# A change to a kernel

A Trainium2 kernel in raw Bass. Each change is traced through the code before it is run; then its result is given, and at the end why.

## The inputs

From the reference program:

~~~python
kernel_name = 'mk_cond_resid_d1_seqx_r4_ac04f9'
~~~

The reference program's inputs, by name, type and shape:

~~~text
x: float32 [32, 64, 1024]
cond_512: float32 [32, 128]
L0_cond_weights: float32 [4, 64, 64, 3]
L0_cond_biases: float32 [4, 64]
L0_cond_mod_w: float32 [4, 64, 128]
L0_cond_mod_b: float32 [4, 64]
~~~

## The kernel

This version passes the check below. Parts that the changes do not touch are left out, as marked.

~~~python
from contextlib import ExitStack
import concourse.bass as bass
from concourse import mybir
F32 = mybir.dt.float32
ACT = mybir.ActivationFunctionType
ALU = mybir.AluOpType
AX_X = mybir.AxisListType.X
# ... lines 8 to 15 stand in the diff
    STYLE = cond.shape[1]
    PAIRS = B // 2
    SCALE2 = 1.0 / (C * K * K)
    SCALE = float(SCALE2 ** 0.5)
    EPS = 1e-8
    BP = B + 2
    NR, NF, NH = 3, 5, 7
    EDGE = 3
    XW = L + 6
    NO, NE = 258, 259
    NM = 255
    BASE = 508
    NX, NO_T, NW = 4, 4, 3
    ctx = ExitStack()
    with ctx:
        def sb(name, shape, dt=F32):
            return ctx.enter_context(nc.sbuf_tensor(name, shape, dt))
        def ps(name, shape):
            return ctx.enter_context(nc.psum_tensor(name, shape, F32))
        def sem(name):
            return ctx.enter_context(nc.semaphore(name))
        def bufs(make, name, n, *a):
            return [make(f"{name}{s}", *a) for s in range(n)]
        ident = sb("ident", [P, P])
# ... lines 40 to 55 stand in the diff
        da = sb("da", [P, LAYERS, B])
# ... lines 57 to 70 stand in the diff
        o_st = sb("o_st", [P, 3, C])
        xe = sb("xe", [C, 2, B, 8])
        xse = sb("xse", [C, 2, B, 8])
        x0e = sb("x0e", [P, 2, B, 7])
        ye = sb("ye", [P, 2, B, 6])
        ze = sb("ze", [P, 2, B, 5])
        yc = sb("yc", [P, B])
        zc = sb("zc", [P, B])
        oc = sb("oc", [P, B])
        oe = sb("oe", [C, B, 2, EDGE])
# ... lines 81 to 87 stand in the diff
        t_sb = bufs(sb, "t_sb", 2, [P, 2, NM])
        r_sb = bufs(sb, "r_sb", 2, [P, 2, 2, NM])
        ot = bufs(sb, "ot", NO_T, [P, L])
        p_m2 = ps("p_m2", [P, 2, 512])
        p_m13 = ps("p_m13", [P, 2, 2, 256])
        p_lo = ps("p_lo", [P, 2, 512])
        p_le = ps("p_le", [P, 2, 512])
        p_R, p_H, p_Ho = p_lo, p_le[:, 0], p_le[:, 1]
        padded = sem("padded")
        zeroed = sem("zeroed")
        ident_made = sem("ident_made")
        w_loaded = sem("w_loaded")
        mw_loaded = sem("mw_loaded")
        cond_loaded = sem("cond_loaded")
        mb_loaded = sem("mb_loaded")
# ... lines 103 to 115 stand in the diff
        sqrt_done = sem("sqrt_done")
        w0s_made = sem("w0s_made")
        lo_done = sem("lo_done")
        le_done = sem("le_done")
        uo_made = sem("uo_made")
        ud_made = sem("ud_made")
        A_made = sem("A_made")
        R_done = sem("R_done")
        R_evac = sem("R_evac")
        H_done = sem("H_done")
        H_evac = sem("H_evac")
# ... lines 127 to 132 stand in the diff
        r_made = sem("r_made")
        out_made = sem("out_made")
        edge_put = sem("edge_put")
        stored = bufs(sem, "stored", NO_T)
# ... lines 137 to 142 stand in the diff
            return pvec[:, v, p:p + 1]
        block = ctx.enter_context(nc.Block())
        @block.gpsimd
        def _(pool):
            pool.memset(ident[:], 0.0).then_inc(zeroed, 1)
# ... lines 148 to 181 stand in the diff
                ends = ot[p % NO_T][:]
                ends = bass.AP(ends.tensor, ends.offset, [list(ends.ap[0]), [L - EDGE, 2], [1, EDGE]])
                pool.tensor_copy(ends, oep[:, p]).then_inc(edge_put, 1)
# ... lines 185 to 194 stand in the diff
                sp.dma_start(xin[p % NX][:, 1:1 + L], x[2 * p:2 * p + 2].rearrange("a c l -> (a c) l"))\
                    .then_inc(x_loaded[p % NX], 16)
            def place_H(p):
                w = Hw[p % NW]
                sp.wait_ge(H_sums, p + 1)
                sp.wait_ge(H_evac, p + 1)
                sp.dma_start(w[C:P, 1], w[0:C, 0]).then_inc(H_placed[p % NW], 16)
                sp.dma_start(w[0:C, 1], w[C:P, 0]).then_inc(H_placed[p % NW], 16)
            def store(p):
                sp.wait_ge(out_made, 2 * (p + 1))
                sp.wait_ge(edge_put, p + 1)
# ... lines 206 to 219 stand in the diff
                    load(p + 4)
                if p + 2 < PAIRS:
                    place_H(p + 2)
                store(p)
            for s in range(NO_T):
# ... lines 225 to 273 stand in the diff
                    for s in range(2):
                        rows = slice(s * C, (s + 1) * C)
                        for h in range(2):
                            i0 = h * BASE + first + k
                            ins = pe.matmul(bank[h * C:(h + 1) * C, s, 0:n], w0s[p % 2][rows, k, :],
                                            xin[p % NX][rows, i0:i0 + 2 * n - 1:2], start=(k == 0),
                                            stop=(k == K - 1), skip_group_check=True)
                ins.then_inc(done, 1)
# ... lines 282 to 307 stand in the diff
            def compose_H(p):
# ... lines 309 to 315 stand in the diff
                                        R_sb[s][0:C, 0:NR].rearrange("p a c -> p (a c)"), start=(c == 0),
                                        stop=(c == NF - 1), skip_group_check=True)
                        if c < NF - 1:
                            pe.matmul(p_Ho[s * C:(s + 1) * C, (c + 1) * C:(c + NR) * C], F_st[C:P, c, :],
                                      R_sb[s][C:P, 0:NR - 1].rearrange("p a c -> p (a c)"), start=(c == 0),
                                      stop=(c == NF - 2), skip_group_check=True)
                ins.then_inc(H_done, 1)
            def tap(p, h, s, blk):
                return Hw[p % NW][h * C:(h + 1) * C, 0 if h == s else 1, blk, :]
            def product(p, bank, j, blocks):
                for k, blk in enumerate(blocks):
# ... lines 327 to 381 stand in the diff
                for h in range(2):
# ... lines 383 to 394 stand in the diff
                                        xse[:, side, :, k:k + 6], start=(k == 0), stop=(k == K - 1),
                                        skip_group_check=True)
                ins.then_inc(put["x0e"], 1)
            def edge_y():
                pe.wait_ge(made["x0e"], 1)
                pe.wait_ge(made["y_st"], 1)
# ... lines 401 to 404 left out
                ins.then_inc(put["ye"], 1)
            def edge_z():
                pe.wait_ge(made["ye"], 1)
# ... lines 408 to 410 left out
                ins.then_inc(put["ze"], 1)
            def edge_out():
                pe.wait_ge(made["ze"], 1)
                for k in range(3):
                    for side in range(2):
                        ins = pe.matmul(p_e[side * C:(side + 1) * C, 0:B * EDGE], o_st[:, k, :],
# ... lines 417 to 467 stand in the diff
            def make_A(p):
                wait(act, R_done, p)
                act.activation(A_sb[:, 0:K], G_mv[:], ACT.Copy, scale=pcol(W_E2, p)).then_inc(A_made, 1)
            def evac_R(p):
                act.wait_ge(R_done, p + 1)
                wait(act, H_done, p)
                for s in range(2):
                    act.activation(R_sb[s][:], p_R[:, s, 0:NR * C].rearrange("p (a c) -> p a c", c=C),
                                   ACT.Copy, scale=col(V_E1, p * 2 + s)).then_inc(R_evac, 1)
# ... lines 477 to 491 stand in the diff
                act.activation(t_sb[p % 2][:], p_m2[:, :, 0:NM], ACT.Identity, scale=pcol(W_D3, p), bias=pcol(W_C, p))\
                   .then_inc(t_made, 1)
# ... lines 494 to 532 stand in the diff
                    evac_odd(p + 1)
                if p + 2 < PAIRS:
                    scale_w0(p + 2)
                if p == 0:
                    act.wait_ge(made["c"], 2)
# ... lines 538 to 545 left out
        def _(dve):
            n_step = [0]
            last = [None]
            def step(ins, name=None):
                if name:
                    ins.then_inc(made[name], 1)
# ... lines 552 to 556 left out
            def then():
                dve.wait_ge(*last[0])
            def tt(o, a, b, op, name=None):
                step(dve.tensor_tensor(o, a, b, op), name)
            def ts(o, a, s1, s2=None, op0=ALU.mult, op1=ALU.bypass, name=None):
                if s2 is None:
                    step(dve.tensor_scalar(o, a, s1, None, op0), name)
                else:
                    step(dve.tensor_scalar(o, a, s1, s2, op0, op1), name)
            def stt(o, a, s1, b, op0, op1, name=None):
                step(dve.scalar_tensor_tensor(out=o, in0=a, scalar=s1, in1=b, op0=op0, op1=op1), name)
            for b in range(NX):
                dve.memset(xin[b][:, 0:1], 0.0)
# ... lines 570 to 608 stand in the diff
                dve.wait_ge(t_made, p + 1)
                wait(dve, out_made, 2 * (p - 1))
                xs = xin[p % NX][:, EDGE + 1:]
                xs = bass.AP(xs.tensor, xs.offset, [list(xs.ap[0]), [BASE, 2], [2, NM], [1, 2]])
                dve.tensor_tensor(r_sb[p % 2][:].rearrange("p h a m -> p h m a"), xs,
                                  t_sb[p % 2][:].unsqueeze(3).to_broadcast([P, 2, NM, 2]), ALU.add).then_inc(r_made, 1)
            def finish(p):
                dve.wait_ge(m13_done, p + 1)
                dve.wait_ge(r_made, p + 1)
                wait(dve, stored[p % NO_T], 16 * (p // NO_T))
                for h in range(2):
                    n0 = EDGE + h * BASE
                    o = ot[p % NO_T][:, n0 + 2 * h:n0 + 2 * NM].rearrange("p (m a) -> p a m", a=2)
                    dve.scalar_tensor_tensor(out=o, in0=p_m13[:, h, :, h:NM], scalar=pcol(W_D3, p),
# ... lines 623 to 677 stand in the diff
                    tt(d[side], src(side, width), bc(scale, rows, width), ALU.mult)
                then()
                for side in range(2):
                    stt(d[side], bc(offset, rows, width), times, d[side], ALU.mult, ALU.add,
                        name if side and name else None)
            def one_after_the_other(side, width):
# ... lines 684 to 686 left out
            def edge_x0():
                dve.wait_ge(put["x0e"], 1)
                edge(x0e[0:C], one_below_the_other, lo, 6, V_A0, V_B0, None)
                then()
                ts(x0e[C:P, :, :, 0:6], x0e[0:C, :, :, 1:7], 1.0, name="x0e")
            def edge_y():
                dve.wait_ge(put["ye"], 1)
# ... lines 694 to 697 left out
            def edge_z():
                dve.wait_ge(put["ze"], 1)
                edge(ze, one_after_the_other, all_, 4, V_E2, V_SB2, "ze")
            def edge_out():
                dve.wait_ge(put["oe"], 1)
                for op in range(3):
                    for side in range(2):
                        d = oe[:, :, side, :]
                        if op == 0:
                            tt(d, one_below_the_other(side, EDGE), bc(V_D3, lo, EDGE), ALU.mult)
                        elif op == 1:
                            ts(d, d, bias[0:C, 3:4], op0=ALU.add)
                        else:
                            first = 4 if side else 1
                            tt(d, d, xe[:, side, :, first:first + EDGE], ALU.add, "oe" if side else None)
# ... lines 713 to 731 stand in the diff
    import numpy as _np
    import concourse.bacc as _bacc
    from concourse import mybir as _mybir
# ... lines 735 to 746 left out
~~~

## The check

Each version is built for the chip and then run in the instruction-level simulator with its race detector on. The run must end, and the outputs must be finite and agree with the reference within bounds. A version can fail by a data race, a semaphore race, a deadlock, NaN or inf, wrong values, a read of memory that it has not written, or a refusal by the build. The simulator fills memory that was never written with NaN and refuses most reads of bytes that still belong to an earlier tile.

## Change 1, to the kernel above

~~~diff
--- before.py
+++ after.py
@@ -8,8 +8,8 @@
 P = 128
 BLUR = (1, 3, 3, 1)
 BLURS = (1, 6, 15, 20, 15, 6, 1)
-V_S0, V_A0, V_B0, V_E1, V_E2, V_D3, V_SB1, V_SB2, NVEC = range(9)
-W_S0, W_D3, W_C, W_E2, NPV = range(5)
+V_A0, V_B0, V_E1, V_E2, V_D3, V_SB1, V_SB2, NVEC = range(8)
+W_S0, W_D3, W_C, W_E2, W_A0, NPV = range(6)
 def modulated_conv_kernel(nc, x, cond, weights, biases, mod_w, mod_b, out):
     B, C, L = x.shape
     LAYERS, _, _, K = weights.shape
@@ -40,16 +40,15 @@
         wn = sb("wn", [C, LAYERS, C, K])
         mwn = sb("mwn", [P, 2, STYLE])
         cn = sb("cn", [B, STYLE])
-        bn = sb("bn", [LAYERS, 2, C])
         biases2 = sb("biases2", [P, 2, LAYERS])
         mbias, bias = biases2[:, 0], biases2[:, 1]
-        mwT = sb("mwT", [P, LAYERS, 2, C])
+        mwT = sb("mwT", [P, LAYERS, C])
         cT = sb("cT", [P, B])
         style = sb("style", [P, LAYERS, B])
         style2 = sb("style2", [P, LAYERS, B])
         wsq = sb("wsq", [C, LAYERS, C, K])
         wsum = sb("wsum", [C, LAYERS, C])
-        wsumT = sb("wsumT", [C, LAYERS, 2, C])
+        wsumT = sb("wsumT", [P, LAYERS, C])
         dt_ = sb("dt_", [P, LAYERS, B])
         dq = sb("dq", [P, LAYERS, B])
         dr = sb("dr", [P, LAYERS, B])
@@ -57,14 +56,15 @@
         dm = sb("dm", [P, LAYERS, B])
         vec = sb("vec", [P, NVEC, BP])
         pvec = sb("pvec", [P, NPV, PAIRS])
-        coef = sb("coef", [C, len(BLURS) + len(BLUR), 1])
-        prod = sb("prod", [C, K, len(BLURS), C])
-        blur1 = sb("blur1", [C, 2 * NF, C])
-        blur = sb("blur", [C, 2, 6, C])
+        cid2 = sb("cid2", [C, 12, C])
+        cid1 = sb("cid1", [C, 8, C])
+        coef = sb("coef", [C, len(BLUR), 1])
+        prod = sb("prod", [C, K, len(BLUR), C])
         F_st = sb("F_st", [P, NF, C])
         V_st = sb("V_st", [P, K, C])
         G_mv = sb("G_mv", [P, K, C])
         w0T = sb("w0T", [P, K, C])
+        w2T = sb("w2T", [P, K, C])
         sqrt_warm = sb("sqrt_warm", [P, 1])
         y_st = sb("y_st", [P, 6, C])
         z_st = sb("z_st", [P, 3, P])
@@ -81,7 +81,7 @@
         oep = sb("oep", [P, PAIRS, 2, EDGE])
         xin = bufs(sb, "xin", NX, [P, XW])
         w0s = bufs(sb, "w0s", 2, [P, K, C])
-        u = [bufs(sb, f"u{s}_", 2, [P, 3, 260]) for s in range(2)]
+        u = bufs(sb, "u", 2, [P, 2, 3, 260])
         A_sb = sb("A_sb", [P, K + 1, C])
         R_sb = bufs(sb, "R_sb", 2, [P, NR, C])
         Hw = bufs(sb, "Hw", NW, [P, 2, NH + 3, C])
@@ -103,13 +103,12 @@
         b_loaded = sem("b_loaded")
         e_loaded = sem("e_loaded")
         x_loaded = bufs(sem, "x_loaded", NX)
-        put = {n: sem(f"put_{n}") for n in ("styleT", "w0T", "w2T", "wsumT", "mbias", "bias", "style", "demod",
+        put = {n: sem(f"put_{n}") for n in ("styleT", "w0T", "w2T", "wsumT", "style", "demod",
                                             "GT", "FT", "oT", "x0e", "ye", "ze", "oe", "yc", "zc", "oc")}
         coef_made = sem("coef_made")
         blur_step = sem("blur_step")
-        blurred = {n: sem(f"blurred_{n}") for n in ("1_twice", "3", "1")}
         copied = {n: sem(f"copied_{n}") for n in ("styleT", "wsumT", "w0T", "G_mv", "V_st", "F_st", "w2T", "o_st")}
-        made = {n: sem(f"made_{n}") for n in ("wsum", "style2", "dt", "s0", "bias", "vec", "y_st", "D3",
+        made = {n: sem(f"made_{n}") for n in ("cid", "wsum", "style2", "dt", "s0", "e2", "e1", "a0", "vec", "y_st", "z_st",
                                               "zc", "xse", "x0e", "ye", "ze", "yc", "c", "oe", "oep")}
         dve_step = sem("dve_step")
         act_step = sem("act_step")
@@ -127,6 +126,7 @@
         H_added = sem("H_added")
         H_sums = sem("H_sums")
         H_placed = bufs(sem, "H_placed", NW)
+        H_crossed = sem("H_crossed")
         m2_done = sem("m2_done")
         m13_done = sem("m13_done")
         t_made = sem("t_made")
@@ -137,6 +137,8 @@
         def wait(eng, s, value):
             if value > 0:
                 eng.wait_ge(s, value)
+        def placed(p):
+            return p // NW + (p % NW > 0)
         def col(v, n):
             return vec[:, v, n:n + 1]
         def pcol(v, p):
@@ -148,34 +150,34 @@
             pool.wait_ge(zeroed, 1)
             pool.affine_select(out=ident[:], in_=ident[:], compare_op=ALU.not_equal, fill=1.0, base=0,
                                pattern=[[-1, P]], channel_multiplier=1).then_inc(ident_made, 1)
-            for j, v in enumerate(BLURS + BLUR):
-                pool.memset(coef[:, j], float(v)).then_inc(coef_made, 1)
-            for t in (blur1, blur, z_st, xe, x0e, ye, ze):
+            for t in (cid2, cid1, z_st, xe, x0e, ye, ze, y_st):
                 pool.memset(t[:], 0.0).then_inc(zeroed, 1)
-            pool.wait_ge(zeroed, 8)
+            for j, v in enumerate(BLUR):
+                pool.memset(coef[:, j], v / 4).then_inc(coef_made, 1)
+            pool.wait_ge(made["s0"], 1)
+            pool.wait_ge(e_loaded, 32)
+            for side in range(2):
+                pool.tensor_tensor(xse[:, side], xe[:, side],
+                                   style[0:C, 0, :].unsqueeze(2).to_broadcast([C, B, 8]), ALU.mult)\
+                    .then_inc(made["xse"], 1)
+            pool.wait_ge(zeroed, 9)
+            pool.wait_ge(copied["w2T"], 1)
+            for dst, src in ((z_st[C:P, 0, 0:C], w2T[C:P, 0]), (z_st[0:C, 1, 0:C], w2T[0:C, 1]),
+                             (z_st[0:C, 1, C:P], w2T[0:C, 0]), (z_st[C:P, 1, 0:C], w2T[C:P, 2]),
+                             (z_st[C:P, 1, C:P], w2T[C:P, 1]), (z_st[0:C, 2, C:P], w2T[0:C, 2])):
+                pool.tensor_copy(dst, src).then_inc(made["z_st"], 1)
+            pool.wait_ge(t_made, 1)
             pool.wait_ge(w_loaded, 16)
-            pool.wait_ge(coef_made, len(BLURS + BLUR))
-            n_step = 0
-            for dst, layer, j0, n, name in ((blur1[:], 1, 0, len(BLURS), "1_twice"),
-                                            (blur[:, 1], 3, len(BLURS), len(BLUR), "3"),
-                                            (blur[:, 0], 1, len(BLURS), len(BLUR), "1")):
-                for k in range(K):
-                    pool.tensor_tensor(prod[:, k, 0:n], wn[:, layer, :, k].unsqueeze(1).to_broadcast([C, n, C]),
-                                       coef[:, j0:j0 + n].to_broadcast([C, n, C]), ALU.mult).then_inc(blur_step, 1)
-                    n_step += 1
-                for k in range(K):
-                    pool.wait_ge(blur_step, n_step)
-                    pool.tensor_tensor(dst[:, k:k + n], dst[:, k:k + n], prod[:, k, 0:n], ALU.add)\
-                        .then_inc(blurred[name] if k == K - 1 else blur_step, 1)
-                    n_step += k < K - 1
-                pool.wait_ge(blurred[name], 1)
-                if name == "1_twice":
-                    pool.wait_ge(made["s0"], 1)
-                    pool.wait_ge(e_loaded, 32)
-                    for side in range(2):
-                        pool.tensor_tensor(xse[:, side], xe[:, side],
-                                           vec[0:C, V_S0, 0:B].unsqueeze(2).to_broadcast([C, B, 8]), ALU.mult)\
-                            .then_inc(made["xse"], 1)
+            pool.wait_ge(coef_made, len(BLUR))
+            n = len(BLUR)
+            for k in range(K):
+                pool.tensor_tensor(prod[:, k], wn[:, 1, :, k].unsqueeze(1).to_broadcast([C, n, C]),
+                                   coef[:].to_broadcast([C, n, C]), ALU.mult).then_inc(blur_step, 1)
+            for k in range(K):
+                pool.wait_ge(blur_step, K + k)
+                pool.tensor_tensor(y_st[0:C, k:k + n], y_st[0:C, k:k + n], prod[:, k], ALU.add).then_inc(blur_step, 1)
+            pool.wait_ge(blur_step, 2 * K)
+            pool.tensor_copy(y_st[C:P, 4:6], y_st[0:C, 2:4]).then_inc(made["y_st"], 1)
             pool.wait_ge(made["oep"], 2)
             for p in range(PAIRS):
                 wait(pool, stored[p % NO_T], 16 * (p // NO_T))
@@ -185,10 +187,6 @@
         @block.sync
         def _(sp):
             sp.dma_start(wn[:], weights.rearrange("l o i k -> o l i k")).then_inc(w_loaded, 16)
-            sp.dma_start(mwn[:], mod_w.rearrange("(t l) c s -> (l c) t s", t=2)).then_inc(mw_loaded, 16)
-            sp.dma_start(cn[:], cond).then_inc(cond_loaded, 16)
-            sp.dma_start(bn[:, 0, :], mod_b).then_inc(mb_loaded, 16)
-            sp.dma_start(bn[:, 1, :], biases).then_inc(b_loaded, 16)
             def load(p):
                 wait(sp, le_done, p - NX + 1)
                 wait(sp, r_made, p - NX + 1)
@@ -206,14 +204,11 @@
                 sp.dma_start(out[2 * p:2 * p + 2].rearrange("a c l -> (a c) l"), ot[p % NO_T][:])\
                     .then_inc(stored[p % NO_T], 16)
             sp.wait_ge(padded, NX)
-            load(0)
-            load(1)
+            for p in range(4):
+                load(p)
             sp.wait_ge(zeroed, 5)
             sp.dma_start(xe[:, 0, :, 1:8], x[:, :, 0:7].rearrange("b c n -> c b n")).then_inc(e_loaded, 16)
             sp.dma_start(xe[:, 1, :, 0:7], x[:, :, L - 7:L].rearrange("b c n -> c b n")).then_inc(e_loaded, 16)
-            load(2)
-            load(3)
-            place_H(0)
             place_H(1)
             for p in range(PAIRS):
                 if p + 4 < PAIRS:
@@ -225,49 +220,56 @@
                 sp.wait_ge(stored[s], 16 * (PAIRS // NO_T))
         @block.tensor
         def _(pe):
-            def taps_transposed(l, c0):
+            def taps_transposed(l, bank, c0):
                 for k in range(K):
                     for h in range(2):
-                        ins = pe.matmul(p_m13[h * C:(h + 1) * C, 0, c0 // 256, c0 % 256 + k * C:c0 % 256 + (k + 1) * C],
+                        ins = pe.matmul(bank[h * C:(h + 1) * C, c0 + k * C:c0 + (k + 1) * C],
                                         wn[:, l, :, k], ident[0:C, 0:C], start=True, stop=True)
                 return ins
-            def biases_down(j, bank):
-                for h in range(2):
-                    ins = pe.matmul(bank[h * C:(h + 1) * C, 0:LAYERS], bn[:, j, :], ident[0:LAYERS, 0:LAYERS],
-                                    start=True, stop=True)
+            def blurred_taps(l, bank, cid, n):
+                for k in range(K):
+                    for h in range(2):
+                        b0 = 2 + h - k
+                        ins = pe.matmul(bank[h * C:(h + 1) * C, 0:n * C], wn[:, l, :, k],
+                                        cid[:, b0:b0 + 2 * n - 1:2, :], start=(k == 0), stop=(k == K - 1),
+                                        skip_group_check=True)
                 return ins
+            b_m13 = [p_m13[:, h].rearrange("p a n -> p (a n)") for h in range(2)]
             pe.wait_ge(ident_made, 1)
-            pe.wait_ge(w_loaded, 16)
-            taps_transposed(0, 0).then_inc(put["w0T"], 1)
             pe.wait_ge(mw_loaded, 16)
             pe.wait_ge(cond_loaded, 16)
+            pe.transpose(p_m2[:, 0, 2 * P:2 * P + B], cn[:], ident[0:B, 0:B])
             for t in range(2):
-                pe.transpose(p_m2[:, 0, t * P:(t + 1) * P], mwn[:, t, :], ident[:])
-            pe.transpose(p_m2[:, 0, 2 * P:2 * P + B], cn[:], ident[0:B, 0:B]).then_inc(put["styleT"], 1)
-            pe.wait_ge(mb_loaded, 16)
-            biases_down(0, p_le[:, 0]).then_inc(put["mbias"], 1)
-            pe.wait_ge(b_loaded, 16)
-            biases_down(1, p_le[:, 1]).then_inc(put["bias"], 1)
+                ins = pe.transpose(p_m2[:, 0, t * P:(t + 1) * P], mwn[:, t, :], ident[:])
+            ins.then_inc(put["styleT"], 1)
+            pe.wait_ge(w_loaded, 16)
+            taps_transposed(0, b_m13[0], 0).then_inc(put["w0T"], 1)
+            pe.wait_ge(copied["styleT"], 1)
+            for l in range(LAYERS):
+                for h in range(2):
+                    ins = pe.matmul(p_m2[h * C:(h + 1) * C, 1, l * B:(l + 1) * B], mwT[:, l], cT[:],
+                                    start=True, stop=True, skip_group_check=True)
+            ins.then_inc(put["style"], 1)
+            for a in range(K):
+                for h in range(2):
+                    ins = pe.matmul(b_m13[1][h * C:(h + 1) * C, a * C:(a + 1) * C], wn[:, 3, :, K - 1 - a],
+                                    ident[0:C, 0:C], start=True, stop=True)
+            ins.then_inc(put["GT"], 1)
             pe.wait_ge(made["wsum"], 1)
             for l in range(LAYERS):
-                ins = pe.transpose(p_lo[0:C, 0, l * C:(l + 1) * C], wsum[:, l, :], ident[0:C, 0:C])
+                for h in range(2):
+                    ins = pe.matmul(p_lo[h * C:(h + 1) * C, 0, l * C:(l + 1) * C], wsum[:, l, :], ident[0:C, 0:C],
+                                    start=True, stop=True)
             ins.then_inc(put["wsumT"], 1)
-            pe.wait_ge(copied["styleT"], 1)
-            for l in range(LAYERS):
-                ins = pe.matmul(p_m2[:, 1, l * B:(l + 1) * B], mwT[:, l].rearrange("p a c -> p (a c)"), cT[:],
-                                start=True, stop=True)
-            ins.then_inc(put["style"], 1)
-            pe.wait_ge(zeroed, 2)
-            for a in range(K):
-                for h in range(2):
-                    ins = pe.matmul(p_m13[h * C:(h + 1) * C, 1, 0, a * C:(a + 1) * C], wn[:, 3, :, K - 1 - a],
-                                    ident[0:C, 0:C], start=True, stop=True)
-            ins.then_inc(put["GT"], 1)
             pe.wait_ge(copied["wsumT"], 1)
             pe.wait_ge(made["style2"], 1)
-            for l in range(LAYERS):
-                ins = pe.matmul(p_m2[:, 0, l * B:(l + 1) * B], wsumT[:, l].rearrange("p a c -> p (a c)"),
-                                style2[0:C, l, :], start=True, stop=True)
+            for j in range(2):
+                for r in range(2):
+                    l = 2 * r + j
+                    for h in range(2):
+                        ins = pe.matmul(p_m2[h * C:(h + 1) * C, r, 256 + j * B:256 + (j + 1) * B],
+                                        wsumT[r * C:(r + 1) * C, l], style2[r * C:(r + 1) * C, l, :],
+                                        start=True, stop=True, skip_group_check=True)
             ins.then_inc(put["demod"], 1)
             def layer0(p, bank, n, first, done):
                 for k in range(K):
@@ -282,26 +284,26 @@
             def layer0_odd(p):
                 pe.wait_ge(w0s_made, p + 1)
                 pe.wait_ge(x_loaded[p % NX], 16 * (p // NX + 1))
-                wait(pe, uo_made, 2 * p)
+                wait(pe, uo_made, p)
                 if p > 0:
                     pe.wait_ge(R_evac, 2 * (p + 1))
                 layer0(p, p_lo, NO, 1, lo_done)
             def layer0_even(p):
-                wait(pe, ud_made, 2 * p)
+                wait(pe, ud_made, p)
                 wait(pe, H_evac, min(p + 1, PAIRS))
                 wait(pe, H_sums, min(p + 1, PAIRS))
                 layer0(p, p_le, NE, 0, le_done)
             def compose_R(p):
                 pe.wait_ge(A_made, p + 1)
                 wait(pe, R_evac, 2 * p)
-                pe.wait_ge(uo_made, 2 * max(p, 1))
+                pe.wait_ge(uo_made, max(p, 1))
                 for b, (even, odd) in enumerate(((((0, 2), 0), ((1,), 0)),
                                                  (((1,), 1), ((0, 2), 0)),
                                                  (((0, 2), 1), ((1, 3), 1)))):
                     for s in range(2):
                         rows = slice(s * C, (s + 1) * C)
                         for h, (blocks, to) in enumerate((even, odd)):
-                            ins = pe.matmul(p_R[h * C:(h + 1) * C, s, to * C:(to + len(blocks)) * C], V_st[rows, b, :],
+                            ins = pe.matmul(p_R[h * C:(h + 1) * C, s, to * C:(to + len(blocks)) * C], V_st[rows, K - 1 - b, :],
                                             A_sb[rows, blocks[0]:blocks[-1] + 1:2, :], start=(b == 0),
                                             stop=(b == K - 1), skip_group_check=True)
                 ins.then_inc(R_done, 1)
@@ -309,7 +311,7 @@
                 wait(pe, H_evac, p)
                 wait(pe, H_sums, p)
                 pe.wait_ge(R_evac, 2 * (p + 1))
-                pe.wait_ge(ud_made, 2 * max(p, 1))
+                pe.wait_ge(ud_made, max(p, 1))
                 for c in range(NF):
                     for s in range(2):
                         ins = pe.matmul(p_H[s * C:(s + 1) * C, c * C:(c + NR) * C], F_st[0:C, c, :],
@@ -327,55 +329,49 @@
                     for s in range(2):
                         for h in range(2):
                             ins = pe.matmul(bank(h)[s * C:(s + 1) * C], tap(p, h, s, blk),
-                                            u[p % 2][s][h * C:(h + 1) * C, j, k:k + NM], start=(k == 0),
+                                            u[p % 2][h * C:(h + 1) * C, s, j, k:k + NM], start=(k == 0),
                                             stop=(k == len(blocks) - 1), skip_group_check=True)
                 return ins
             def product_2(p):
-                pe.wait_ge(H_placed[p % NW], 32 * (p // NW + 1))
-                pe.wait_ge(uo_made, 2 * (p + 1))
+                if p == 0:
+                    pe.wait_ge(H_crossed, 2)
+                else:
+                    pe.wait_ge(H_placed[p % NW], 32 * placed(p))
+                pe.wait_ge(uo_made, p + 1)
                 wait(pe, t_made, p)
                 product(p, lambda h: p_m2[:, h, 0:NM], 1, (7, 8, 9, 0)).then_inc(m2_done, 1)
             def product_1(p):
-                pe.wait_ge(ud_made, 2 * (p + 1))
+                pe.wait_ge(ud_made, p + 1)
                 wait(pe, out_made, 2 * p)
                 product(p, lambda h: p_m13[:, h, 0, 0:NM], 0, (6, 4, 2, 0))
             def product_3(p):
                 product(p, lambda h: p_m13[:, h, 1, 0:NM], 2, (5, 3, 1)).then_inc(m13_done, 1)
-            pe.wait_ge(copied["w0T"], 1)
             layer0_odd(0)
-            pe.wait_ge(made["bias"], 1)
-            wait(pe, w0s_made, 1)
             layer0(0, p_le, NE, 0, le_done)
+            pe.wait_ge(copied["V_st"], 1)
+            compose_R(0)
+            pe.wait_ge(made["cid"], 1)
+            pe.wait_ge(made["dt"], 1)
+            blurred_taps(1, p_m2[:, 1], cid2, NF).then_inc(put["FT"], 1)
+            taps_transposed(2, b_m13[0], 256).then_inc(put["w2T"], 1)
             pe.wait_ge(made["vec"], 1)
-            pe.wait_ge(blurred["1_twice"], 1)
-            for m in range(NF):
-                ins = pe.transpose(p_m2[:, 1, m * C:(m + 1) * C],
-                                   blur1[:, 2 * m:2 * m + 2, :].rearrange("p t i -> p (t i)"), ident[0:C, 0:C])
-            ins.then_inc(put["FT"], 1)
-            taps_transposed(2, 256).then_inc(put["w2T"], 1)
-            pe.wait_ge(made["dt"], 1)
             for k in range(K):
                 for h in range(2):
                     ins = pe.matmul(p_m2[h * C:(h + 1) * C, 0, 0:B], wn[:, 1, :, k], vec[0:C, V_B0, 0:B],
                                     start=(k == 0), stop=(k == K - 1), skip_group_check=True)
             ins.then_inc(put["yc"], 1)
-            pe.wait_ge(copied["V_st"], 1)
-            pe.wait_ge(ud_made, 2)
-            compose_R(0)
+            pe.wait_ge(copied["F_st"], 1)
+            compose_H(0)
+            pe.wait_ge(copied["G_mv"], 1)
+            blurred_taps(3, b_m13[1], cid1, 3).then_inc(put["oT"], 1)
+            compose_R(1)
+            pe.wait_ge(made["z_st"], 6)
+            pe.wait_ge(made["yc"], 1)
             pe.wait_ge(copied["w2T"], 1)
-            pe.wait_ge(made["yc"], 1)
             for k in range(3):
                 ins = pe.matmul(p_m13[:, 0, 0, 0:B], z_st[:, k, :], yc[:], start=(k == 0), stop=(k == 2))
             ins.then_inc(put["zc"], 1)
-            pe.wait_ge(copied["F_st"], 1)
-            compose_H(0)
-            pe.wait_ge(blurred["3"], 1)
-            pe.wait_ge(copied["G_mv"], 1)
-            for m in range(3):
-                ins = pe.transpose(p_m13[:, 1, 0, m * C:(m + 1) * C],
-                                   blur[:, 1, 2 * m:2 * m + 2, :].rearrange("p t i -> p (t i)"), ident[0:C, 0:C])
-            ins.then_inc(put["oT"], 1)
-            compose_R(1)
+            compose_H(1)
             pe.wait_ge(made["zc"], 1)
             pe.wait_ge(copied["o_st"], 1)
             for k in range(3):
@@ -383,12 +379,10 @@
                     ins = pe.matmul(p_m13[h * C:(h + 1) * C, 1, 0, 0:B], o_st[:, k, :], zc[:], start=(k == 0),
                                     stop=(k == 2), skip_group_check=True)
             ins.then_inc(put["oc"], 1)
-            compose_H(1)
-            pe.wait_ge(zeroed, 8)
             p_e = p_m2[:, 0]
             def edge_x0():
                 pe.wait_ge(made["xse"], 2)
-                pe.wait_ge(made["yc"], 1)
+                pe.wait_ge(zeroed, 9)
                 for k in range(K):
                     for side in range(2):
                         ins = pe.matmul(p_e[side * C:(side + 1) * C, 0:B * 6], w0T[0:C, k, :],
@@ -417,51 +411,56 @@
                                         ze[:, side, :, k:k + EDGE], start=(k == 0), stop=(k == 2),
                                         skip_group_check=True)
                 ins.then_inc(put["oe"], 1)
-            edge_x0()
             for p in range(PAIRS):
                 if p + 1 < PAIRS:
                     layer0_odd(p + 1)
                     layer0_even(p + 1)
-                if p == 0:
+                if p == 1:
                     pe.wait_ge(made["x0e"], 1)
-                if p == 1:
+                if p == 2:
                     pe.wait_ge(made["ze"], 1)
-                if p == 2:
+                if p == 3:
                     pe.wait_ge(made["oe"], 1)
                 product_2(p)
                 if p + 2 < PAIRS:
                     compose_R(p + 2)
+                if p == 0:
+                    pe.wait_ge(made["c"], 2)
                 product_1(p)
+                if p < 3:
+                    pe.wait_ge(t_made, p + 1)
                 if p == 0:
-                    pe.wait_ge(t_made, 1)
+                    edge_x0()
+                if p == 1:
                     edge_y()
-                if p == 1:
-                    pe.wait_ge(t_made, 2)
+                if p == 2:
                     edge_out()
                 if p + 2 < PAIRS:
                     compose_H(p + 2)
                 product_3(p)
-                if p == 0:
+                if p == 1:
                     edge_z()
         @block.scalar
         def _(act):
             def copy(o, a, signal=act_step):
                 act.activation(o, a, ACT.Copy).then_inc(signal, 1)
+            act.dma_start(mwn[:], mod_w.rearrange("(t l) c s -> (l c) t s", t=2)).then_inc(mw_loaded, 16)
+            act.dma_start(cn[:], cond).then_inc(cond_loaded, 16)
+            for h in range(2):
+                act.dma_start(mbias[h * C:(h + 1) * C], mod_b.rearrange("l c -> c l"), allow_slow_non_contiguous=True)\
+                   .then_inc(mb_loaded, 16)
+            for h in range(2):
+                act.dma_start(bias[h * C:(h + 1) * C], biases.rearrange("l c -> c l"), allow_slow_non_contiguous=True)\
+                   .then_inc(b_loaded, 16)
             act.wait_ge(padded, 1)
             act.activation(sqrt_warm[:], xin[0][:, 0:1], ACT.Sqrt)
+            act.wait_ge(put["styleT"], 1)
+            copy(cT[:], p_m2[:, 0, 2 * P:2 * P + B])
+            copy(mwT[:], p_m2[:, 0, 0:2 * P].rearrange("p (l c) -> p l c", c=C), copied["styleT"])
             act.wait_ge(put["w0T"], 1)
             copy(w0T[:], p_m13[:, 0, 0, 0:3 * C].rearrange("p (k c) -> p k c", c=C), copied["w0T"])
-            act.wait_ge(put["styleT"], 1)
-            copy(cT[:], p_m2[:, 0, 2 * P:2 * P + B])
-            for h in range(2):
-                copy(mwT[:, :, h, :], p_m2[:, 0, 0:2 * P].rearrange("p (l c) -> p l c", c=C),
-                     copied["styleT"] if h else act_step)
             act.wait_ge(put["wsumT"], 1)
-            for h in range(2):
-                copy(wsumT[:, :, h, :], p_lo[0:C, 0, 0:LAYERS * C].rearrange("p (l c) -> p l c", c=C),
-                     copied["wsumT"] if h else act_step)
-            act.wait_ge(put["GT"], 1)
-            copy(G_mv[:], p_m13[:, 1, 0, 0:K * C].rearrange("p (a c) -> p a c", c=C), copied["G_mv"])
+            copy(wsumT[:], p_lo[:, 0, 0:LAYERS * C].rearrange("p (l c) -> p l c", c=C), copied["wsumT"])
             def scale_w0(p):
                 wait(act, le_done, p - 1)
                 act.activation(w0s[p % 2][:], w0T[:], ACT.Copy, scale=pcol(W_S0, p)).then_inc(w0s_made, 1)
@@ -477,15 +476,13 @@
             def evac_odd(p):
                 act.wait_ge(lo_done, p + 1)
                 wait(act, m13_done, p - 1)
-                for s in range(2):
-                    act.activation(u[p % 2][s][:, 1, 0:NO], p_lo[:, s, 0:NO], ACT.Copy, scale=col(V_A0, p * 2 + s))\
-                       .then_inc(uo_made, 1)
+                act.activation(u[p % 2][:, :, 1, 0:NO], p_lo[:, :, 0:NO], ACT.Copy).then_inc(uo_made, 1)
             def evac_H(p):
                 act.wait_ge(H_done, p + 1)
                 wait(act, m13_done, p - NW + 1)
-                wait(act, H_placed[p % NW], 32 * (p // NW))
-                act.activation(Hw[p % NW][:, 0, 0:NH], p_H[:, 0:NH * C].rearrange("p (a c) -> p a c", c=C), ACT.Copy)\
-                   .then_inc(H_evac, 1)
+                wait(act, H_placed[p % NW], 32 * placed(p - NW))
+                act.activation(Hw[p % NW][:, 0, 0:NH], p_H[:, 0:NH * C].rearrange("p (a c) -> p a c", c=C), ACT.Copy,
+                               scale=pcol(W_A0, p)).then_inc(H_evac, 1)
             def scale_2(p):
                 act.wait_ge(m2_done, p + 1)
                 wait(act, r_made, p - 1)
@@ -494,39 +491,37 @@
             act.wait_ge(copied["w0T"], 1)
             act.wait_ge(made["s0"], 1)
             scale_w0(0)
-            scale_w0(1)
-            act.wait_ge(w_loaded, 16)
-            act.wait_ge(padded, NX + 2)
-            V = wn[:, 2].rearrange("o i k -> o k i")
-            for b in range(K):
-                copy(V_st[0:C, b], V[:, K - 1 - b])
-                copy(V_st[C:P, b], V[:, K - 1 - b], copied["V_st"] if b == K - 1 else act_step)
+            act.wait_ge(put["GT"], 1)
+            copy(G_mv[:], p_m13[:, 1, 0, 0:K * C].rearrange("p (a c) -> p a c", c=C), copied["G_mv"])
             act.wait_ge(made["dt"], 1)
             act.activation(dq[:], dt_[:], ACT.Sqrt).then_inc(sqrt_done, 1)
-            act.wait_ge(made["vec"], 1)
+            act.wait_ge(w_loaded, 16)
+            V = wn[:, 2].rearrange("o i k -> o k i")
+            copy(V_st[0:C], V)
+            copy(V_st[C:P], V, copied["V_st"])
+            evac_odd(0)
+            act.wait_ge(made["e2"], 1)
             act.wait_ge(copied["G_mv"], 1)
+            act.wait_ge(padded, NX + 2)
             make_A(0)
-            evac_odd(0)
+            act.wait_ge(made["e1"], 1)
+            evac_R(0)
             act.wait_ge(put["FT"], 1)
             act.activation(F_st[:], p_m2[:, 1, 0:NF * C].rearrange("p (a c) -> p a c", c=C), ACT.Copy,
                            scale=1.0 / 32).then_inc(copied["F_st"], 1)
-            act.wait_ge(zeroed, 4)
+            make_A(1)
             act.wait_ge(put["w2T"], 1)
-            w2T = p_m13[:, 0, 1, 0:3 * C].rearrange("p (k c) -> p k c", c=C)
-            copy(z_st[C:P, 0, 0:C], w2T[C:P, 0])
-            copy(z_st[0:C, 1, 0:C], w2T[0:C, 1])
-            copy(z_st[0:C, 1, C:P], w2T[0:C, 0])
-            copy(z_st[C:P, 1, 0:C], w2T[C:P, 2])
-            copy(z_st[C:P, 1, C:P], w2T[C:P, 1])
-            copy(z_st[0:C, 2, C:P], w2T[0:C, 2], copied["w2T"])
-            evac_R(0)
-            make_A(1)
+            copy(w2T[:], p_m13[:, 0, 1, 0:3 * C].rearrange("p (k c) -> p k c", c=C), copied["w2T"])
+            scale_w0(1)
+            act.wait_ge(made["a0"], 1)
             evac_H(0)
+            act.wait_ge(H_sums, 1)
+            act.activation(Hw[0][0:C, 1], Hw[0][C:P, 0], ACT.Copy).then_inc(H_crossed, 1)
+            evac_R(1)
+            make_A(2)
             act.wait_ge(put["oT"], 1)
             act.activation(o_st[:], p_m13[:, 1, 0, 0:3 * C].rearrange("p (a c) -> p a c", c=C), ACT.Copy,
                            scale=0.125).then_inc(copied["o_st"], 1)
-            evac_R(1)
-            make_A(2)
             evac_H(1)
             for p in range(PAIRS):
                 if p + 1 < PAIRS:
@@ -570,39 +565,40 @@
                 dve.memset(xin[b][:, 1 + L:XW], 0.0).then_inc(padded, 1)
             for t in (vec, A_sb):
                 dve.memset(t[:], 0.0).then_inc(padded, 1)
+            dve.wait_ge(ident_made, 1)
+            dve.wait_ge(zeroed, 3)
+            for cid, coefs in ((cid2, BLURS), (cid1, BLUR)):
+                for j, v in enumerate(coefs):
+                    ts(cid[:, 2 + j], ident[0:C, 0:C], float(v),
+                       name="cid" if cid is cid1 and j == len(coefs) - 1 else None)
             dve.wait_ge(w_loaded, 16)
             tt(wsq[:], wn[:], wn[:], ALU.mult)
             then()
             step(dve.tensor_reduce(wsum[:], wsq[:], AX_X, ALU.add), "wsum")
-            dve.wait_ge(put["mbias"], 1)
-            ts(mbias, p_le[:, 0, 0:LAYERS], 1.0)
-            then()
-            dve.wait_ge(put["bias"], 1)
-            ts(bias, p_le[:, 1, 0:LAYERS], 1.0, name="bias")
             dve.wait_ge(put["style"], 1)
+            dve.wait_ge(mb_loaded, 32)
             dve.wait_ge(padded, NX + 1)
             tt(style[:], p_m2[:, 1, 0:LAYERS * B].rearrange("p (l b) -> p l b", b=B),
                mbias.unsqueeze(2).to_broadcast([P, LAYERS, B]), ALU.add)
             then()
+            tt(style2[:], style[:], style[:], ALU.mult, "style2")
             ts(pvec[0:C, W_S0], style[0:C, 0, 0:B:2], 1.0)
-            ts(pvec[C:P, W_S0], style[C:P, 0, 1:B:2], 1.0)
-            ts(vec[:, V_S0, 0:B], style[:, 0, :], 1.0, name="s0")
-            tt(style2[:], style[:], style[:], ALU.mult, "style2")
+            ts(pvec[C:P, W_S0], style[C:P, 0, 1:B:2], 1.0, name="s0")
             def make_diffs(p):
-                for s in range(2):
-                    dve.wait_ge(le_done, p + 1)
-                    dve.wait_ge(uo_made, 2 * p + s + 1)
-                    wait(dve, m13_done, p - 1)
-                    even = p_le[:, s, 0:NO]
-                    even = bass.AP(even.tensor, even.offset, [list(even.ap[0]), [1, 2], [1, NO]])
-                    dve.scalar_tensor_tensor(out=u[p % 2][s][:, 0:3:2, 0:NO], in0=even, scalar=col(V_A0, p * 2 + s),
-                                             in1=u[p % 2][s][:, 1, 0:NO].unsqueeze(1).to_broadcast([P, 2, NO]),
-                                             op0=ALU.mult, op1=ALU.subtract).then_inc(ud_made, 1)
+                dve.wait_ge(le_done, p + 1)
+                dve.wait_ge(uo_made, p + 1)
+                wait(dve, m13_done, p - 1)
+                even = p_le[:, :, 0:NO]
+                even = bass.AP(even.tensor, even.offset, [list(even.ap[0]), list(even.ap[1]), [1, 2], [1, NO]])
+                dve.tensor_tensor(u[p % 2][:, :, 0:3:2, 0:NO], even,
+                                  u[p % 2][:, :, 1, 0:NO].unsqueeze(2).to_broadcast([P, 2, 2, NO]), ALU.subtract)\
+                   .then_inc(ud_made, 1)
             def sum_taps(p):
                 dve.wait_ge(H_evac, p + 1)
                 w = Hw[p % NW]
-                dve.tensor_tensor(w[:, 0, 1:6], p_Ho[:, C:6 * C].rearrange("p (a c) -> p a c", c=C), w[:, 0, 1:6],
-                                  ALU.add).then_inc(H_added, 1)
+                dve.scalar_tensor_tensor(out=w[:, 0, 1:6], in0=p_Ho[:, C:6 * C].rearrange("p (a c) -> p a c", c=C),
+                                         scalar=pcol(W_A0, p), in1=w[:, 0, 1:6], op0=ALU.mult, op1=ALU.add)\
+                   .then_inc(H_added, 1)
                 dve.wait_ge(H_added, p + 1)
                 dve.tensor_tensor(w[:, 0, 9:6:-1], w[:, 0, 2:7:2], w[:, 0, 1:6:2], ALU.add).then_inc(H_sums, 1)
             def add_x(p):
@@ -623,55 +619,55 @@
                                              in1=r_sb[p % 2][:, h, :, h:NM], op0=ALU.mult, op1=ALU.add)\
                        .then_inc(out_made, 1)
             dve.wait_ge(put["demod"], 1)
-            ts(dt_[:], p_m2[:, 0, 0:LAYERS * B].rearrange("p (l b) -> p l b", b=B), SCALE2, EPS,
+            ts(dt_[:].rearrange("p (r j) b -> p r (j b)", r=2), p_m2[:, :, 256:256 + 2 * B], SCALE2, EPS,
                ALU.mult, ALU.add, "dt")
             dve.wait_ge(sqrt_done, 1)
             step(dve.reciprocal(dr[:], dq[:]))
             then()
-            tt(da[:], dr[:], dr[:], ALU.mult)
-            then()
-            tt(da[:], da[:], dt_[:], ALU.mult)
-            then()
-            ts(da[:], da[:], -0.5 * SCALE, 1.5 * SCALE, ALU.mult, ALU.add)
-            then()
-            tt(dm[:], dr[:], da[:], ALU.mult)
-            then()
+            tt(da[:], dr[:], dt_[:], ALU.mult)
+            then()
+            stt(da[:], da[:], -0.5 * SCALE, dr[:], ALU.mult, ALU.mult)
+            then()
+            stt(dm[:], da[:], 1.5 * SCALE, dr[:], ALU.add, ALU.mult)
+            then()
+            halves = [(slice(s * C, (s + 1) * C), slice(s, B, 2)) for s in range(2)]
+            for s, (rows, of) in enumerate(halves):
+                tt(pvec[rows, W_E2], style[rows, 3, of], dm[rows, 2, of], ALU.mult, "e2" if s else None)
+            tt(vec[:, V_E1, 0:B], style[:, 2, :], style[:, 1, :], ALU.mult, "e1")
+            for s, (rows, of) in enumerate(halves):
+                tt(pvec[rows, W_A0], dm[rows, 1, of], dm[rows, 0, of], ALU.mult, "a0" if s else None)
+            dve.wait_ge(b_loaded, 32)
+            ts(vec[:, V_B0, 0:B], dm[:, 1, :], bias[:, 0:1], name="vec")
+            make_diffs(0)
             tt(vec[:, V_E2, 0:B], style[:, 3, :], dm[:, 2, :], ALU.mult)
-            tt(pvec[0:C, W_E2], style[0:C, 3, 0:B:2], dm[0:C, 2, 0:B:2], ALU.mult)
-            tt(pvec[C:P, W_E2], style[C:P, 3, 1:B:2], dm[C:P, 2, 1:B:2], ALU.mult)
-            tt(vec[:, V_E1, 0:B], style[:, 2, :], style[:, 1, :], ALU.mult)
             tt(vec[:, V_A0, 0:B], dm[:, 1, :], dm[:, 0, :], ALU.mult)
-            ts(vec[:, V_B0, 0:B], dm[:, 1, :], bias[:, 0:1], name="vec")
             ts(vec[:, V_D3, 0:B], dm[:, 3, :], 1.0)
-            ts(pvec[0:C, W_D3], dm[0:C, 3, 0:B:2], 1.0)
-            ts(pvec[C:P, W_D3], dm[C:P, 3, 1:B:2], 1.0)
+            for rows, of in halves:
+                ts(pvec[rows, W_D3], dm[rows, 3, of], 1.0)
             ts(vec[:, V_SB1, 0:B], style[:, 2, :], bias[:, 1:2])
             ts(vec[:, V_SB2, 0:B], style[:, 3, :], bias[:, 2:3])
             then()
-            make_diffs(0)
             dve.wait_ge(put["yc"], 1)
             tt(yc[:], p_m2[:, 0, 0:B], vec[:, V_E1, 0:B], ALU.mult)
             then()
             stt(yc[:], vec[:, V_SB1, 0:B], 2.0, yc[:], ALU.mult, ALU.add, "yc")
+            sum_taps(0)
+            dve.wait_ge(H_sums, 1)
+            dve.tensor_scalar(Hw[0][C:P, 1], Hw[0][0:C, 0], 1.0, None, ALU.mult).then_inc(H_crossed, 1)
             dve.wait_ge(put["zc"], 1)
             tt(zc[:], p_m13[:, 0, 0, 0:B], vec[:, V_E2, 0:B], ALU.mult)
             then()
             tt(zc[:], zc[:], vec[:, V_SB2, 0:B], ALU.add, "zc")
-            sum_taps(0)
+            sum_taps(1)
+            dve.wait_ge(put["oc"], 1)
+            tt(oc[:], p_m13[:, 1, 0, 0:B], vec[:, V_D3, 0:B], ALU.mult)
+            then()
+            for s, (rows, of) in enumerate(halves):
+                ts(pvec[rows, W_C], oc[rows, of], bias[rows, 3:4], op0=ALU.add, name="c")
+            dve.wait_ge(zeroed, 9)
             def bc(v, rows, width):
                 return vec[rows, v, 0:B].unsqueeze(2).to_broadcast([rows.stop - rows.start, B, width])
             lo, all_ = slice(0, C), slice(0, P)
-            dve.wait_ge(put["oc"], 1)
-            tt(oc[:], p_m13[:, 1, 0, 0:B], vec[:, V_D3, 0:B], ALU.mult)
-            then()
-            for s in range(2):
-                rows = slice(s * C, (s + 1) * C)
-                ts(pvec[rows, W_C], oc[rows, s:B:2], bias[rows, 3:4], op0=ALU.add, name="c")
-            sum_taps(1)
-            dve.wait_ge(blurred["1"], 1)
-            ts(y_st[0:C], blur[:, 0], 0.25)
-            ts(y_st[C:P, 2:6], blur[:, 0, 0:4], 0.25, name="y_st")
-            dve.wait_ge(zeroed, 8)
             def edge(dst, src, rows, width, scale, offset, name, times=1.0):
                 d = [dst[:, side, :, 1 - side:1 - side + width] for side in range(2)]
                 for side in range(2):
@@ -713,19 +709,20 @@
                     then()
                 for s in range(2):
                     ts(oep[s * C:(s + 1) * C], oe[:, s:B:2], 1.0, name="oep")
-            edge_x0()
             for p in range(PAIRS):
                 if p + 1 < PAIRS:
                     make_diffs(p + 1)
                 add_x(p)
                 if p == 0:
+                    edge_x0()
+                if p == 1:
                     edge_y()
-                if p == 1:
+                if p == 2:
                     edge_out()
                 if p + 2 < PAIRS:
                     sum_taps(p + 2)
                 finish(p)
-                if p == 0:
+                if p == 1:
                     edge_z()
 _INS = ["x", "cond_512", "L0_cond_weights", "L0_cond_biases", "L0_cond_mod_w", "L0_cond_mod_b"]
 def kernel(**inputs):
~~~

### Trace

1. The hunks in order.
   - Constants: `V_S0` goes, giving NVEC=7. `W_A0`=4 comes, giving NPV=5.
   - SBUF: `mwT`, `wsumT` and `u` are reshaped; `bn`, `blur1` and `blur` go; `cid2`, `cid1` and `w2T` come.
   - Semaphores: `made` names and `H_crossed` are added, `blurred` is dropped, and `placed(p)` is new.
   - Pool: the blur work becomes memsets, `xse`, `z_st` and `y_st`.
   - DMA: small loads move to the scalar queue; four x loads come first; `place_H(0)` goes.
   - PE: setup matmuls are rewritten over p_m2, p_m13, p_lo and p_le, and edge work moves one pair later.
   - Scalar and vector: A0 moves from `u` to `Hw`, diffs and evacuations are merged, and setup is reordered.

2. Zeroing. The memset of ident gives `zeroed`=1, then cid2 2, cid1 3, z_st 4, xe 5, x0e 6, ye 7, ze 8, y_st 9. DVE waits 3 for the cid tiles, sync waits 5 for xe, and the y_st and edge work waits 9. Every threshold lands on its tile.

3. Style. `cn` goes to p_m2 bank 0, columns 256 on, and mwn to 0:256; `styleT` sits on the last transpose. Scalar copies both before `copied["styleT"]`. Style then fills both halves of bank 1 from `mwT[:, l]`. The bias columns come from two DMAs of 16 each, and the waits are 32, the full sum.

4. Does demod overwrite style before it is read? It waits `made["style2"]`, which follows a `then()` on the style sum that read bank 1. Layer l=2r+j goes to bank r, column 256+j*B, from rows r*C. Each row tile keeps its own bank here; the Trainium skill's PSUM page says that different row tiles are not able to access the same bank at the same time. The view `p (r j) b -> p r (j b)` returns the same l.

5. Blur by matmul. b0=2+h-k runs 0..3. For n=5 the last index is 3+8=11 in a tile of 12; for n=3 it is 3+4=7 in a tile of 8. The coefficient met is 2m+h-k, which is the old `blur1[2m+h]` sum. Unwritten indices (0,1,9..11 and 0,1,6,7) are memset zeros. PE waits `cid` and `dt`, so style and demod in bank 1 are already read. `start` at k=0 covers different quadrants for h=0 and h=1.

6. Are other PSUM reuses open? `taps_transposed(2, b_m13[0], 256)` shares bank 0 with the w0T copy. PE passed `w0s_made` 1, which scalar raises after `copied["w0T"]`. oT in bank 1 waits `copied["G_mv"]`; zc in bank 0 waits `copied["w2T"]`; oc in bank 1 waits `copied["o_st"]`. yc in p_m2 bank 0 follows `dt`, and product_2(0) follows `made["yc"]`. product_1(0) writes p_m13 after `made["c"]` reaches 2, raised by two steps after oc was read. These orders hold by bank.

7. Demod algebra. `da=dr*dt`, then `-0.5S*da*dr`, then `(da+1.5S)*dr`, equals the old formula, with `then()` between. Pair rows s take samples s::2, the old split.

8. A0 moved. `u` is now raw. `Hw` rows s*C of column 0 belong to sample 2p+s, and `pcol(W_A0,p)` has that sample on those rows. The addend p_Ho is scaled by the same scalar in `sum_taps`, and the crossed copy is made after the sums. The contraction is over these rows, so the factor lands on the same channel. V_st is stored unreversed and read at K-1-b: the same tap.

9. make_diffs. The even AP is [P],[512,2],[1,2],[1,258]; its furthest element is 258, inside NE=259. The output has three free dims, as `add_x` uses on a tensor_tensor. Counts dropped from 2 to 1 per pair, and the waits read p, p+1 and max(p,1) accordingly. For p=2: PE waits ud_made 2, m13_done is waited at 1 and slot 0 is free.

10. H placement. placed(1)=1, placed(2)=1, placed(3)=1, placed(4)=2, placed(6)=2. Slot 0 sees its first DMA at pair 3, so 32 fits. evac_H(0..2) get -1, 0, 0: no wait. evac_H(3) gets placed(0)=0, but waits m13_done 1, after pair 0's readers. evac_H(4) waits 32 on slot 1. `H_crossed`: scalar and vector each add one after H_sums 1, and PE waits for the total 2.

11. Startup deadlock? Scalar evac_odd(0) precedes its `e2` wait, and DVE raises e2, e1, a0 and vec before make_diffs(0) waits uo_made 1. PE then runs R(0), FT, w2T, yc and H(0). Scalar evac_H(0) lets DVE sum_taps(0) go, both crossings finish, and evac_R(1) follows. PE's `z_st` 6 needs pool, which needs s0, e_loaded and `copied["w2T"]`, all earlier. compose_H(1) needs R_evac 4, H_evac 1 and H_sums 1. The chain advances.

12. Loop deadlock from the later edges? store(0) waits for oep, now made in pair 2. Sync has already done load(4) and place_H(2), so PE reaches product_2(2) and edge_out. DVE edge_out follows add_x(2). Then store(0) passes and place_H(3) serves product_2(3). finish first waits on a store at p=4.

13. Edge bank p_m2[:,0]. edge_x0 runs after t_made 1, product_2(1) waits x0e, edge_y runs after t_made 2, product_2(2) waits ze, edge_out runs after t_made 3, product_2(3) waits oe. Pool's wait of t_made 1 precedes y_st, needed only in pair 1, so no cycle forms.

14. y_st values. Pool's prod increments reach K=3; adds wait 3, 4 and 5, the copy waits 6. v/4 replaces the 0.25. But rows C:P now hold only 4:6, where the old code wrote 2:6; 2:4 is zero. Is 2:4 read on those rows? The edge_y matmul lines are left out. The old code never wrote rows C:P at 0:2, so those were not read; a full-row read at 4:6 plus a half-row read at 0:2 fits six taps in two phases. A full-row read at 2:4 would also fit, so the printed lines do not decide it.

15. z_st copies keep partitions, disjoint after the zeroing. The y_st copy crosses from partition 0 to 64 on pool; no printed rule forbids it. xse reads `style` directly after s0, which follows the finished style sum. The removed tiles free more space than cid and w2T take.

16. No race, cycle or unwritten read was met. The riskiest new access is the reused p_m13 bank at product_1(0), closed by `pe.wait_ge(made["c"], 2)`. The remaining doubt is the narrowed y_st half, which would show as wrong values. The forecast is a pass.

Verdict before the run: it passes the check (chance of passing: 78 in 100).

### Result

The version passed the check. It also gave the right result on a Trainium2 chip.

## Why change 1 passed

A near version failed with a data race:

~~~text
PsumBankConflict: PSUM bank conflict (core 0): PE WRITE(p_m13) and the earlier DVE READ(p_m13) both use PSUM bank 3, partitions 0-31, and nothing orders them: the earlier instruction is DVE instruction #56 and engine PE is only synchronized with DVE instructions through #55.
Prior Instruction I-2665 : DVE TensorTensor wait:S[put_oc]>=1 out=[dt.float32@oc_set:[[32, 128], [1, 32]]] in=[dt.float32@p_m13_set+512:[[1024, 128], [1, 32]], dt.float32@vec_set+136:[[238, 128], [1, 32]]] op=AluOpType.mult  update:S[dve_step]++1
[cut]
~~~

From that version to this one:

~~~diff
--- before.py
+++ after.py
@@ -425,4 +425,6 @@
                 if p + 2 < PAIRS:
                     compose_R(p + 2)
+                if p == 0:
+                    pe.wait_ge(made["c"], 2)
                 product_1(p)
                 if p < 3:
~~~

The easiest place to break is the second half of `p_m13`. DVE reads it in `tt(oc[:], p_m13[:, 1, 0, 0:B], ...)`, and `product_1(0)` then writes `p_m13[:, h, 0, 0:NM]` for h=1 in the same bank.

In the near version the waits before that write reach DVE only as far as `H_sums` 2, from `sum_taps(1)`, likely the #55 of the message. `H_crossed`, `uo_made` and `ud_made` 1 add nothing later. The message names the oc read, #56: `wait:S[put_oc]>=1`, `p_m13_set+512`, bank 3, against a PE write. Its PE instruction is cut; it is likely the h=1 part of `product_1(0)`.

This version adds `pe.wait_ge(made["c"], 2)` just before `product_1(p)` at p=0. Both "c" steps stand after `then()` on oc, so count 2 proves that the read has ended.

The earlier kernel had other cover: at p=0 PE waited `made["x0e"]` before `product_2`, and DVE's `edge_x0` followed oc. The change moved that wait to p=1.

The deciding rule, no unordered access of two engines to one bank and quadrant, is in the message and on the Trainium skill's PSUM page, which counts even disjoint columns. A chip run of the near version is not run.

The trace in hindsight. The forecast was right. Step 6 decided it: `made["c"]` reaches 2 by two steps after the oc read, and step 16 names the same access and line. Step 6 did not ask whether another wait already covered the bank; the near run shows that none did. Step 14 rests on the left-out `edge_y` lines: whether rows C:P of `y_st` are read at 2:4 stayed open, and the matching outputs settle that no harmful read happens. Step 15 closed the Pool copy across partitions with "no printed rule forbids it"; the build, simulator and chip results settle this use.

To carry over. When a setup stage that PE waited on moves later in a pipelined kernel, list the reads in other engines that this wait also covered, and find for each reused PSUM bank a wait that reaches past its last read.
